# Four graph-network layers with graph convolutions, masked attention and normalisation

A Trainium2 kernel in raw Bass, and a series of changes to it. Each change is traced through the code, then its result is given.

The kernel runs four layers over 8 graphs of 1024 nodes with 128 features, keeping the node features in `keep.x_all`. `layer1` works through a list of jobs per trip: the tensor engine fills eight PSUM banks in turn, the scalar and vector engines empty them, and `filled`, `act_out` and `dve_out` count the jobs. `layer3` runs 32 steps per graph, one per row tile and head: `scores`, `row_min`, `exponential`, `turn`, `evacuate` and `attend` form a pipeline across engines, and each engine's `step` looks ahead or behind through `at`. Finished pairs of row tiles pass through `copy_sum`, `turn_out`, `finish`, `norm.pool` and `store`, while `prepare` readies the next graph through the same PSUM tile `pX`. Semaphores, some with starting credits from `CREDIT`, order the handovers.

## The inputs

The reference program's inputs, by name, type and shape:

~~~text
x: float32 [8, 1024, 128]
adj: float32 [1024, 1024]
L0_gnn_W: float32 [128, 128]
L0_gnn_b_lin: float32 [128]
L0_gnn_b: float32 [128]
L1_gnn_W1: float32 [128, 256]
L1_gnn_W2: float32 [256, 512]
L1_gnn_W3: float32 [512, 128]
L2_gnn_W1: float32 [256, 128]
L2_gnn_b1: float32 [256]
L2_gnn_g1: float32 [256]
L2_gnn_be1: float32 [256]
L2_gnn_W2: float32 [128, 256]
L2_gnn_b2: float32 [128]
L2_gnn_g2: float32 [128]
L2_gnn_be2: float32 [128]
L3_gnn_W: float32 [128, 384]
~~~

## The kernel

This version passes the check below. Parts that the changes do not touch are left out, as marked.

~~~python
from contextlib import ExitStack
import concourse.bass as bass
import concourse.mybir as mybir
F32 = mybir.dt.float32
F32R = mybir.dt.float32r
BF16 = mybir.dt.bfloat16
ALU = mybir.AluOpType
ACT = mybir.ActivationFunctionType
AX = mybir.AxisListType
P = 128
NB = 8
N = 1024
NT = N // P
C = 128
BANK = 512
HALVES = N // BANK
BC = NT * C
NEG = -1e16
NO_EDGE = -1e30
EPS = 1e-5
def as_f32(ap):
    return ap.bitcast(F32)
class Mem:
    def __init__(self, nc, ctx, tag):
        self.nc, self.ctx, self.tag = nc, ctx, tag
    def sb(self, name, shape, dt=F32):
        return self.ctx.enter_context(self.nc.sbuf_tensor(f"{self.tag}_{name}", shape, dt))
    def ps(self, name, shape, dt=F32):
        return self.ctx.enter_context(self.nc.psum_tensor(f"{self.tag}_{name}", shape, dt))
    def sem(self, name):
        return self.ctx.enter_context(self.nc.semaphore(f"{self.tag}_{name}"))
# ... lines 32 to 46 left out
        def _(sp):
            for t in range(NT):
                sp.dma_start(a_f[:, t, :], adj[t * P:(t + 1) * P, :]).then_inc(adj_in[t], 16)
            for b in range(NB):
                sp.dma_start(keep.x_all[:, b * BC:(b + 1) * BC].rearrange("p (t c) -> p t c", c=C),
                             x[b].rearrange("(t p) c -> p t c", p=P)).then_inc(x_in, 16)
            sp.wait_ge(x_in, 16 * NB)
        @block.gpsimd
        def _(pool):
            nc.gpsimd.memset(keep.ident[:], 0.0).then_inc(zeroed, 1)
            pool.wait_ge(zeroed, 1)
            nc.gpsimd.affine_select(out=keep.ident[:], in_=keep.ident[:], compare_op=ALU.not_equal, fill=1.0,
                                    base=0, pattern=[[-1, P]], channel_multiplier=1).then_inc(ident_done, 1)
        @block.vector
        def _(dve):
            dve.wait_ge(ident_done, 1)
            nc.vector.tensor_copy(keep.ident_b[:], keep.ident[:]).then_inc(ident_cast, 1)
            for t in range(NT):
                dve.wait_ge(adj_in[t], 16)
                nc.vector.tensor_tensor(a2[:, t, :], a_f[:, t, :], a_f[:, t, :], ALU.mult).then_inc(a2_done, 1)
                nc.vector.tensor_scalar(keep.neg_a[:, t, :], a_f[:, t, :], -1.0, None, ALU.mult).then_inc(a_done, 1)
        @block.tensor
        def _(pe):
            pe.wait_ge(ident_cast, 1)
            pe.wait_ge(a2_done, NT)
            for mt in range(NT):
                if mt >= 4:
                    pe.wait_ge(ev_done, mt - 3)
                for t in range(NT):
                    last = nc.tensor.transpose(pt[:, mt % 4, t * P:(t + 1) * P],
                                               a2[:, t, mt * P:(mt + 1) * P], keep.ident_b[:])
                last.then_inc(tr_done, 1)
        @block.scalar
        def _(act):
            for mt in range(NT):
                act.wait_ge(tr_done, mt + 1)
                nc.scalar.copy(keep.a2t[:, mt, :], pt[:, mt % 4, :]).then_inc(ev_done, 1)
# ... lines 84 to 110 left out
    def pool(self, nc, pool, y, out, n, slot):
        shape = [P, self.width, C]
        mean, var = self.mv[:, slot, :, 0], self.mv[:, slot, :, 1]
        pool.wait_ge(self.mv_ready, (n + 1) * self.width)
        nc.gpsimd.tensor_tensor(self.ve[:, slot, :], var, self.consts[:, 0, :], ALU.add).then_inc(self.pool_own, 1)
        nc.gpsimd.tensor_tensor(y, y, mean[:, :, None].broadcast_to(shape), ALU.subtract).then_inc(self.pool_own, 1)
        pool.wait_ge(self.pool_own, 2 + 3 * n + 2)
        nc.gpsimd.tensor_tensor(self.rstd[:, slot, :], self.ve[:, slot, :], self.consts[:, 1, :], ALU.pow).then_inc(self.pool_own, 1)
        pool.wait_ge(self.pool_own, 2 + 3 * n + 3)
        pool.sem_inc(self.pool_passed, 1)
        nc.gpsimd.tensor_tensor(out, y, self.rstd[:, slot, :, None].broadcast_to(shape), ALU.mult).then_inc(self.normed, 1)
def walk(eng, steps, lead, tail, step):
    def where(b, par, first, last):
        def at(k):
            if k < 0:
                return None if first else (b - 1, 1 - par, k + steps)
            if k >= steps:
                return None if last else (b + 1, 1 - par, k - steps)
            return b, par, k
# ... lines 130 to 142 left out
def layer0(nc, W, b_lin, b_out, keep):
    PAIRS = NT // 2
    PW = 2 * P
    PREP = 6
    STEPS = NT
    with ExitStack() as ctx:
# ... lines 149 to 174 left out
        CREDIT = {"t_done": 2, "et_ps1": 4, "et_done0": 1, "et_done1": 1, "v_ps": 2, "o_ps": 2, "y_done": 1, "x_left": 1}
        w_in = s["w_in"]
        block = ctx.enter_context(nc.Block())
        def done(eng, name, count):
            eng.wait_ge(s[name], count + CREDIT.get(name, 0))
        def free(eng, name, use):
            eng.wait_ge(s[name], use + 1)
        @block.sync
        def _(sp):
            sp.dma_start(w_f[:], W).then_inc(w_in, 16)
            sp.dma_start(bl[:], b_lin.rearrange("(p o) -> p o", o=1)).then_inc(w_in, 16)
            sp.dma_start(bo[:], b_out.rearrange("(o c) -> o c", o=1).broadcast_to([P, C])).then_inc(w_in, 16)
# ... lines 187 to 236 left out
            def step(at, st):
                if now := at(st):
                    turn(*now)
                if ahead := at(st + 3):
                    scores(*ahead)
                if (behind := at(st - 1)) and behind[2] % 2 == 1:
                    attend(behind[0], behind[1], behind[2] // 2)
                if (behind := at(st - 2)) and behind[2] % 2 == 1:
                    turn_out(behind[0], behind[1], behind[2] // 2)
                if 0 <= st < PREP and (later := at(st + STEPS)):
                    prepare(later[0], later[1], st)
# ... lines 248 to 253 left out
            def prepare(b, par, j):
                kind, n = divmod(j, 2)
                part = slice(n * BANK, (n + 1) * BANK)
                act.wait_ge(s["x_ps"], b * PREP + j + 1)
                if kind == 0:
                    nc.scalar.copy(xT[:, part], pX[:]).then_inc(s["x_left"], 1)
                elif kind == 1:
                    nc.scalar.activation(hT[:, part], pX[:], ACT.Identity, bias=bl[:]).then_inc(s["hT_done"], 1)
                    act.wait_ge(s["hT_done"], b * HALVES + n + 1)
                    nc.scalar.copy(hT_hi[par][:, part], hT[:, part]).then_inc(s["hi_done"], 1)
                else:
                    nc.scalar.copy(h_n[par][:, 4 * n:4 * n + 4, :].rearrange("p t c -> p (t c)"), pX[:]).then_inc(s["x_left"], 1)
# ... lines 266 to 269 left out
            def evacuate(b, par, st):
                if st % 2 == 0:
                    free(act, "v_ps", b * PAIRS + st // 2)
                for k in range(2):
                    done(act, f"et_ps{k}", b * STEPS + st + 1)
                    nc.scalar.copy(et[st // 2 % 2][:, 4 * k:4 * k + 4, (st % 2) * P:(st % 2 + 1) * P],
                                   pE[k][:].rearrange("p (j i) -> p j i", i=P)).then_inc(s[f"et_done{k}"], 1)
# ... lines 277 to 280 left out
            def step(at, st):
                if ahead := at(st + 1):
                    exponential(*ahead)
                if now := at(st):
                    evacuate(*now)
                if (behind := at(st - 1)) and behind[2] % 2 == 1:
                    copy_sum(behind[0], behind[1], behind[2] // 2)
                if 0 <= st < PREP and (later := at(st + STEPS)):
                    prepare(later[0], later[1], st)
# ... lines 290 to 294 left out
        def _(pool):
# ... lines 296 to 300 left out
            def take_x(b, par, first):
                if not first:
                    pool.wait_ge(s["x_ps"], (b - 1) * PREP + 2)
                    pool.wait_ge(s["xb_done"], b)
                nc.gpsimd.tensor_copy(xc[:], keep.x_all[:, bass.ds(b * BC, BC)]).then_inc(s["x_cur"], 1)
                pool.wait_ge(s["x_cur"], b + 1)
                if not first:
                    free(pool, "y_done", (b - 1) * PAIRS)
                nc.gpsimd.tensor_tensor(xb[:, par], xc[:].rearrange("p (t c) -> p t c", c=C),
                                        bo[:, None, :].broadcast_to([P, NT, C]), ALU.add).then_inc(s["xb_done"], 1)
            def step(at, st):
                if st == 0 and (later := at(STEPS)):
                    take_x(later[0], later[1], False)
                if (behind := at(st - 3)) and behind[2] % 2 == 1:
                    b, par, ib = behind[0], behind[1], behind[2] // 2
                    norm.pool(nc, pool, y[:, ib % 2], keep.x_all[:, bass.ds(b * BC + ib * PW, PW)].rearrange("p (t c) -> p t c", c=C),
                              b * PAIRS + ib, ib % 2)
# ... lines 318 to 320 left out
        def _(dve):
            def prepare(b, par, j):
                kind, n = divmod(j, 2)
                if kind == 1:
                    part = slice(n * BANK, (n + 1) * BANK)
                    dve.wait_ge(s["hi_done"], b * HALVES + n + 1)
                    nc.vector.tensor_tensor(hT_lo[par][:, part], hT[:, part], as_f32(hT_hi[par][:, part]), ALU.subtract)\
                        .then_inc(s["x_left"], 1)
            def masked(b, par, st):
                done(dve, "s_ps", b * STEPS + st + 1)
# ... lines 331 to 336 left out
            def row_min(b, par, st):
                dve.wait_ge(s["u_done"], b * STEPS + st + 1)
                dve.sem_inc(s["passed"], 1)
                nc.vector.tensor_tensor_reduce(out=e_s[:, st % 4, :], in0=e_s[:, st % 4, :], in1=t_s[:, st % 4, :],
                                               scale=1.0, scalar=3e38, op0=ALU.add, op1=ALU.min,
                                               accum_out=rmin[:, st:st + 1]).then_inc(s["l_done"], 1)
            def finish(b, par, ib):
                two = slice(2 * ib, 2 * ib + 2)
                nc.vector.reciprocal(rinv[:, two], rsum[:, two]).then_inc(s["rinv_done"], 1)
                dve.wait_ge(s["rinv_done"], b * PAIRS + ib + 1)
                done(dve, "o_ps", b * PAIRS + ib + 1)
                if ib == 0:
                    dve.wait_ge(s["xb_done"], b + 1)
                norm.wait_slot(dve, b * PAIRS + ib)
                for i2 in range(2):
                    t = 2 * ib + i2
# ... lines 353 to 356 left out
                norm.vector(nc, dve, y[:, ib % 2], b * PAIRS + ib, ib % 2)
            def step(at, st):
                if ahead := at(st + 3):
                    masked(*ahead)
                if ahead := at(st + 2):
                    row_min(*ahead)
                if ahead := at(st + 3):
                    no_edge(*ahead)
                if (behind := at(st - 2)) and behind[2] % 2 == 1:
                    finish(behind[0], behind[1], behind[2] // 2)
                if 0 <= st < PREP and (later := at(st + STEPS)):
                    prepare(later[0], later[1], st)
# ... lines 369 to 371 left out
class Order:
    def __init__(self, jobs):
        self.jobs = jobs
        self.index = {j: n for n, (j, _) in enumerate(jobs)}
        self.trip = {"p": len(jobs), "a": sum("a" in e for _, e in jobs), "d": sum("d" in e for _, e in jobs)}
    def bank(self, job):
        return self.index[job] % 8
    def count(self, who, job):
        n = self.index[job] + 1
        return n if who == "p" else sum(who in e for _, e in self.jobs[:n])
# ... lines 382 to 384 left out
def split_weights(nc, dve, pairs, sem):
    for n, (w, hi, lo) in enumerate(pairs):
        nc.vector.tensor_copy(hi, w).then_inc(sem, 1)
        dve.wait_ge(sem, 2 * n + 1)
        nc.vector.tensor_tensor(lo, w, as_f32(hi), ALU.subtract).then_inc(sem, 1)
def layer1(nc, W1, W2, W3, keep):
    H1, H2 = W1.shape[1], W2.shape[1]
    B1, B2 = H1 // P, H2 // P
    G = 2
# ... lines 394 to 412 left out
    with ExitStack() as ctx:
# ... lines 414 to 428 left out
        def bank(job):
            return ps[order.bank(job)]
        @block.sync
        def _(sp):
            sp.dma_start(w1_f[:], W1).then_inc(s["w_in"], 16)
            sp.dma_start(w2_f[:].rearrange("p (k h) -> p k h", h=H2), W2.rearrange("(k p) h -> p k h", p=P)).then_inc(s["w_in"], 16)
            sp.dma_start(w3[:], W3.rearrange("(k p) h -> p k h", p=P)).then_inc(s["w_in"], 16)
        @block.tensor
        def _(pe):
            pe.wait_ge(s["w_split"], 4)
            with pe.Fori(0, NB // G) as r:
                def emptied(job):
                    by = dict(order.jobs)[job]
                    if "d" in by:
                        pe.wait_ge(dve_out, r * dp + order.count("d", job))
                    else:
                        pe.wait_ge(act_out, r * ap + order.count("a", job))
                def free(job):
                    before = order.before(job)
                    if before:
                        emptied(before[0])
                def over_nodes(job, g, col, n):
                    free(job)
                    width = H1 if job[0] == "y2" else C
                    for t in range(NT):
                        at = t * width + col
                        for k, v in enumerate((n_hi[g], n_lo[g])):
                            last = nc.tensor.matmul(bank(job)[:], v[:, at:at + P], keep.a2t[:, t, n * BANK:(n + 1) * BANK],
                                                    start=t == 0 and k == 0, stop=t == NT - 1 and k == 1)
                    last.then_inc(filled, 1)
                def h2(g, n):
                    for q in range(B2):
# ... lines 461 to 467 left out
                        last.then_inc(filled, 1)
                def s3(g, n):
                    job = ("s3", g, n)
                    free(job)
# ... lines 472 to 475 left out
                            last = nc.tensor.matmul(bank(job)[:, t * P:(t + 1) * P], h2t[g][:, q, t * P:(t + 1) * P], w3[:, q, :],
                                                    start=q == 0, stop=q == B2 - 1)
                    last.then_inc(filled, 1)
                for g in range(G):
                    pe.wait_ge(s["x_lo"], r * G + g + 1)
                    for n in range(HALVES):
                        over_nodes(("y1", g, n), g, 0, n)
                for g in range(G):
                    for n in range(NT // 2):
                        job = ("h1", g, n)
                        free(job)
                        emptied(("y1", g, n // 2))
                        for t in (2 * n, 2 * n + 1):
# ... lines 489 to 520 left out
        def _(act):
            with act.Fori(0, NB // G) as r:
                def out(dst, job, func=ACT.Copy):
                    act.wait_ge(filled, r * pp + order.count("p", job))
                    nc.scalar.activation(dst, bank(job)[:], func).then_inc(act_out, 1)
                for job, by in order.jobs:
                    if "a" not in by:
# ... lines 528 to 538 left out
                    elif kind == "s3":
                        out(n_hi[g][:, n * BANK:(n + 1) * BANK], job)
                    elif kind == "z":
                        out(zt[:, g, n, :], job)
        @block.gpsimd
        def _(pool):
            norm.pool_init(nc, pool)
            with pool.Fori(0, NB // G) as r:
                for g in range(G):
                    for n in range(HALVES):
                        x_half = keep.x_all[:, bass.ds((r * G + g) * BC + n * BANK, BANK)].rearrange("p (t c) -> p t c", c=C)
                        norm.pool(nc, pool, y[:, n], x_half, (r * G + g) * HALVES + n, n)
        @block.vector
        def _(dve):
            dve.wait_ge(s["w_in"], 48)
            split_weights(nc, dve, ((w1_f[:], w1_hi[:], w1_lo[:]), (w2_f[:], w2_hi[:], w2_lo[:])), s["w_split"])
            with dve.Fori(0, NB // G) as r:
                def low(dst, hi, job):
                    dve.wait_ge(act_out, r * ap + order.count("a", job))
                    nc.vector.tensor_tensor(dst, bank(job)[:], as_f32(hi), ALU.subtract).then_inc(dve_out, 1)
                def low_relu(dst, hi, job):
                    dve.wait_ge(act_out, r * ap + order.count("a", job))
                    nc.vector.scalar_tensor_tensor(out=dst, in0=bank(job)[:], scalar=0.0, in1=as_f32(hi),
                                                   op0=ALU.max, op1=ALU.subtract).then_inc(dve_out, 1)
                for g in range(G):
                    x_g = keep.x_all[:, bass.ds((r * G + g) * BC, BC)]
                    nc.vector.tensor_copy(n_hi[g][:, 0:BC], x_g).then_inc(s["x_hi"], 1)
                    dve.wait_ge(s["x_hi"], r * G + g + 1)
                    nc.vector.tensor_tensor(n_lo[g][:, 0:BC], x_g, as_f32(n_hi[g][:, 0:BC]), ALU.subtract).then_inc(s["x_lo"], 1)
                for job, by in order.jobs:
                    if "d" not in by:
                        continue
                    kind, g, n = job[0], job[1], job[-1]
                    part = slice(n * BANK, (n + 1) * BANK)
                    if kind == "y1":
                        low(f_lo[g][:, part], f_hi[g][:, part], job)
                    elif kind == "h1":
# ... lines 576 to 579 left out
                    elif kind == "h2":
                        dve.wait_ge(filled, r * pp + order.count("p", job))
                        nc.vector.tensor_scalar(h2t[g][:, n, :], bank(job)[:], 0.0, None, ALU.max).then_inc(dve_out, 1)
                    elif kind == "s3":
                        low(n_lo[g][:, part], n_hi[g][:, part], job)
                    elif kind == "o":
                        x_half = keep.x_all[:, bass.ds((r * G + g) * BC + n * BANK, BANK)]
                        dve.wait_ge(filled, r * pp + order.count("p", job))
                        group = (r * G + g) * HALVES + n
                        norm.wait_slot(dve, group)
                        nc.vector.tensor_tensor(y[:, n].rearrange("p t c -> p (t c)"), bank(job)[:], x_half, ALU.add).then_inc(dve_out, 1)
                        dve.wait_ge(dve_out, r * dp + order.count("d", job))
                        norm.vector(nc, dve, y[:, n], group, n)
def layer2_graph(nc, W1, W2, keep, l2):
    with ExitStack() as ctx:
        m = Mem(nc, ctx, "l2g")
        H = W1.shape[0]
        KH = H // P
        w1, w2 = m.sb("w1", [P, KH, C]), m.sb("w2", [P, H])
        wt_f = m.sb("wt_f", [P, 2 * H])
# ... lines 600 to 612 left out
        def _(sp):
            sp.dma_start(w1[:], W1.rearrange("(k p) d -> p k d", p=P)).then_inc(s["w_in"], 16)
            sp.dma_start(w2[:], W2).then_inc(s["w_in"], 16)
        @block.gpsimd
        def _(pool):
            nc.gpsimd.memset(ones[:], 1.0).then_inc(s["init"], 1)
            nc.gpsimd.memset(expo[:], -0.5).then_inc(s["init"], 1)
            pool.wait_ge(s["init"], 2)
            pool.wait_ge(s["deg_done"], 1)
            nc.gpsimd.tensor_tensor(l2.dinv[:], deg[:], expo[:], ALU.pow).then_inc(s["dinv_done"], 1)
# ... lines 623 to 642 left out
        def _(act):
            for mt in range(NT):
                act.wait_ge(s["tr_done"], mt + 1)
                nc.scalar.activation(keep.a2t[:, mt, :], pt[:, mt % 4, :], ACT.Copy, scale=-1.0).then_inc(s["ev_done"], 1)
            act.wait_ge(s["w_ps"], 1)
            nc.scalar.copy(wt_f[:], pw[:]).then_inc(s["wt_done"], 1)
            act.wait_ge(s["pd_done"], 1)
            nc.scalar.copy(l2.dinv_all[:], pd[:].rearrange("p a b -> p (a b)")).then_inc(s["bc_done"], 1)
        @block.vector
        def _(dve):
            nc.vector.tensor_reduce(rows[:], keep.neg_a[:], axis=AX.X, op=ALU.add).then_inc(s["rows_done"], 1)
            for mt in range(NT):
                dve.wait_ge(s["ev_done"], mt + 1)
                d = keep.a2t[:, mt, mt * P:(mt + 1) * P]
                nc.vector.tensor_tensor(d, as_f32(d), keep.ident[:], ALU.add).then_inc(s["diag_done"], 1)
            dve.wait_ge(s["diag_done"], NT)
            nc.vector.tensor_reduce(cols[:], as_f32(keep.a2t[:]), axis=AX.X, op=ALU.add).then_inc(s["cols_done"], 1)
            for mt in range(NT):
                if mt >= 2:
                    dve.wait_ge(s["dd_done"], mt - 1)
                nc.vector.tensor_tensor_reduce(out=scratch[:, mt % 2, :], in0=as_f32(keep.a2t[:, mt, mt * P:(mt + 1) * P]), in1=keep.ident[:],
                                               scale=1.0, scalar=0.0, op0=ALU.mult, op1=ALU.add,
                                               accum_out=diag[:, mt:mt + 1]).then_inc(s["dd_done"], 1)
            dve.wait_ge(s["rows_done"], 1)
            dve.wait_ge(s["cols_done"], 1)
            nc.vector.scalar_tensor_tensor(out=dpart[:], in0=rows[:], scalar=-1.0, in1=cols[:], op0=ALU.mult, op1=ALU.add).then_inc(s["own"], 1)
            dve.wait_ge(s["dd_done"], NT)
            dve.wait_ge(s["own"], 1)
            nc.vector.scalar_tensor_tensor(out=deg[:], in0=dpart[:], scalar=1.0, in1=diag[:], op0=ALU.add, op1=ALU.subtract).then_inc(s["deg_done"], 1)
            dve.wait_ge(s["dinv_done"], 1)
            for t in range(NT):
# ... lines 674 to 676 left out
def layer2_hidden(nc, b1, keep, l2):
    G, KH = 2, 2
# ... lines 679 to 685 left out
    with ExitStack() as ctx:
# ... lines 687 to 695 left out
        def bank(job):
            return ps[order.bank(job)]
        @block.sync
        def _(sp):
            for k in range(KH):
                sp.dma_start(b_s[:, k:k + 1], b1[k * P:(k + 1) * P].rearrange("(p o) -> p o", o=1)).then_inc(s["b_in"], 16)
        @block.tensor
        def _(pe):
            with pe.Fori(0, NB // G) as r:
                def emptied(job):
                    if "d" in dict(order.jobs)[job]:
                        pe.wait_ge(dve_out, r * dp + order.count("d", job))
                    else:
                        pe.wait_ge(act_out, r * ap + order.count("a", job))
                for g in range(G):
                    pe.wait_ge(s["x_lo"], r * G + g + 1)
                    for n in range(HALVES):
                        job = ("agg", g, n)
# ... lines 714 to 730 left out
        def _(act):
            act.wait_ge(s["b_in"], 16 * KH)
            with act.Fori(0, NB // G) as r:
                for job, by in jobs:
                    g, n = job[1], job[-1]
                    part = slice(n * BANK, (n + 1) * BANK)
                    if job[0] == "agg":
                        act.wait_ge(s["agg_done"], r * dp + order.count("d", job))
                        nc.scalar.copy(a_hi[g][:, part], agg[g][:, part]).then_inc(act_out, 1)
                    else:
                        act.wait_ge(filled, r * pp + order.count("p", job))
                        act.sem_inc(s["passed"], 1)
                        nc.scalar.activation(l2.hT[:, job[2], bass.ds((r * G + g) * N + n * BANK, BANK)], bank(job)[:],
                                             ACT.Identity, bias=b_s[:, job[2]:job[2] + 1]).then_inc(act_out, 1)
        @block.vector
        def _(dve):
            with dve.Fori(0, NB // G) as r:
# ... lines 748 to 755 left out
                for job, by in jobs:
# ... lines 757 to 763 left out
                    else:
                        k = job[2]
                        dve.wait_ge(act_out, r * ap + order.count("a", job))
                        nc.vector.bn_stats(l2.stats[:, k, bass.ds(((r * G + g) * HALVES + n) * 6, 6)],
                                           l2.hT[:, k, bass.ds((r * G + g) * N + n * BANK, BANK)]).then_inc(s["stats"], 1)
def batch_norm_terms(nc, dve, stats, g, be, t, sems, k, done):
    own, var_ready, rstd_ready = sems
    nc.vector.bn_aggr(t["mv"][:, k, :], stats).then_inc(own, 1)
# ... lines 772 to 777 left out
    dve.wait_ge(own, 3 * k + 3)
    nc.vector.tensor_tensor(t["shift"][:, k:k + 1], be, t["mean_s"][:, k:k + 1], ALU.subtract).then_inc(done, 1)
def norm_tiles(m, count):
    t = {n: m.sb(f"bn_{n}", [P, count]) for n in ("ve", "rstd", "scale", "mean_s", "shift", "expo")}
    t["mv"] = m.sb("bn_mv", [P, count, 2])
    return t
def layer2_output(nc, g1, be1, b2, g2, be2, keep, l2):
    KH, H = 2, 2 * P
    with ExitStack() as ctx:
# ... lines 787 to 804 left out
        def _(sp):
            for i, v in enumerate((g1, be1)):
                for k in range(KH):
                    sp.dma_start(gb1[:, i, k:k + 1], v[k * P:(k + 1) * P].rearrange("(p o) -> p o", o=1)).then_inc(s["w_in"], 16)
            for k, v in enumerate((b2, g2, be2)):
                sp.dma_start(gb2[:, k:k + 1], v.rearrange("(p o) -> p o", o=1)).then_inc(s["w_in"], 16)
# ... lines 811 to 869 left out
        def _(dve):
# ... lines 871 to 874 left out
            with dve.Fori(0, NB // 2) as r:
                b = 2 * r
                for g in range(2):
                    dve.wait_ge(s["r_done"], (b + g + 1) * KH)
                    nc.vector.tensor_copy(r_hi[:, g], r_f[:, g]).then_inc(s["r_hi"], 1)
                    dve.wait_ge(s["r_hi"], b + g + 1)
                    nc.vector.tensor_tensor(r_lo[:, g], r_f[:, g], as_f32(r_hi[:, g]), ALU.subtract).then_inc(s["r_lo"], 1)
                for g in range(2):
                    dve.wait_ge(s["o_done"], b + g + 1)
                    for n in range(HALVES):
                        nc.vector.bn_stats(stats2[:, bass.ds(((b + g) * HALVES + n) * 6, 6)],
                                           oT[:, bass.ds((b + g) * N + n * BANK, BANK)]).then_inc(s["stats"], 1)
            dve.wait_ge(s["stats"], NB * HALVES)
            batch_norm_terms(nc, dve, stats2[:], gb2[:, 1:2], gb2[:, 2:3], t2, (s["own2"], s["var2"], s["rstd2"]), 0, s["bn2"])
            with dve.Fori(0, NB // 2) as r:
                b = 2 * r
                for g in range(2):
                    x_g = keep.x_all[:, bass.ds((b + g) * BC, BC)]
                    dve.wait_ge(s["z_ps"], b + g + 1)
                    norm.wait_slot(dve, b + g)
                    nc.vector.tensor_tensor(y[:, g].rearrange("p t c -> p (t c)"), flat(pz[g]), x_g, ALU.add).then_inc(s["y_done"], 1)
                    dve.wait_ge(s["y_done"], b + g + 1)
                    norm.vector(nc, dve, y[:, g], b + g, g)
def layer2(nc, W1, b1, g1, be1, W2, b2, g2, be2, keep):
    H = W1.shape[0]
# ... lines 900 to 910 left out
def layer3(nc, W, keep, out):
    NH, HD = 4, 32
    PAIRS = NT // 2
    STEPS = NT * NH
    PW = 2 * P
    SCALE = float(HD) ** -0.5
    X, K, V, Q = range(4)
    PREP = {9: (X, 0), 10: (X, 1), 11: (K, 0), 12: (K, 1), 17: (V, 0), 18: (V, 1), 19: (Q, 0), 20: (Q, 1)}
    ORDER = list(PREP.values())
    NP = len(ORDER)
    BOTH = range(1, STEPS, 4)
    ATTEND = {0: [0], 1: [1], 2: [2], 3: [3], 4: [4], 5: [5], 6: [6, 7]}
    LOADS = 16 * 4 * NH
    with ExitStack() as ctx:
        m = Mem(nc, ctx, "l3")
        w = m.sb("w", [P, 3 * C])
        has_edge = m.sb("has_edge", [P, 3, NT])
# ... lines 928 to 947 left out
        CREDIT = {"l_done": 2, "et_ps1": 4, "et_done0": 1, "et_done1": 1, "v_ps": 2, "oT_done": 1, "o_ps": 2, "x_left": 1}
        block = ctx.enter_context(nc.Block())
        def done(eng, name, count):
            eng.wait_ge(s[name], count + CREDIT.get(name, 0))
        def free(eng, name, use):
            eng.wait_ge(s[name], use + 1)
        @block.sync
        def _(sp):
            sp.dma_start(w[:, 0:2 * C], W[:, 0:2 * C]).then_inc(s["out_done0"], 16)
            sp.dma_start(w[:, 2 * C:3 * C], W[:, 2 * C:3 * C]).then_inc(s["out_done1"], 16)
            def stack_k(b, par):
                done(sp, "x_left", b * NP + ORDER.index((K, 1)) + 1)
                for g in range(4):
                    for h in range(NH):
                        sp.dma_start(as_f32(k4[par][g * HD:(g + 1) * HD, h, :]),
                                     as_f32((hi_s, lo_s)[g % 2][h * HD:(h + 1) * HD, :])).then_inc(s["k_in"], 16)
            def stack_q(b, half):
                part = slice(half * BANK, (half + 1) * BANK)
                for g in range(4):
                    for h in range(NH):
                        sp.dma_start(as_f32(q4[g * HD:(g + 1) * HD, h, part]),
                                     as_f32((hi_s, lo_s)[g // 2][h * HD:(h + 1) * HD, part])).then_inc(s[f"q_in{half}"], 16)
            def store(b, v):
                norm.wait_done(sp, b * PAIRS + v)
                sp.sem_inc(s["sp_passed"], 1)
                sp.dma_start(out[bass.ds(b, 1), v * PW:(v + 1) * PW, :].rearrange("o (t p) c -> p (o t) c", p=P), y[:, v % 2])\
                    .then_inc(s[f"out_done{v % 2}"], 16)
            def step(at, st):
                if (behind := at(st - 12)) and behind[2] % 8 == 7:
                    store(behind[0], behind[2] // 8)
                if st == 13 and (later := at(st + STEPS)):
                    stack_k(later[0], later[1])
                if st == 21 and (later := at(st + STEPS)):
                    done(sp, "x_left", later[0] * NP + NP)
                    sp.sem_inc(s["sp_passed"], 1)
                    done(sp, "s_ps", (later[0] - 1) * STEPS + STEPS // 2)
                    stack_q(later[0], 0)
                if st == STEPS - 1 and (later := at(st + STEPS)):
                    done(sp, "s_ps", later[0] * STEPS)
                    stack_q(later[0], 1)
            stack_k(0, 0)
            done(sp, "x_left", NP)
            stack_q(0, 0)
            stack_q(0, 1)
            walk(sp, STEPS, 0, 12, step)
            for k in range(2):
                sp.wait_ge(s[f"out_done{k}"], 16 * (NB * PAIRS // 2 + 1))
        @block.gpsimd
        def _(pool):
            for name, n in CREDIT.items():
                for _ in range(n):
                    pool.sem_inc(s[name], 1)
            norm.pool_init(nc, pool)
            def take_x(b, par, first):
                if not first:
                    pool.wait_ge(s["v_ps"], (b - 1) * PAIRS + CREDIT["v_ps"])
                nc.gpsimd.tensor_copy(v_n[par][:].rearrange("p t c -> p (t c)"), keep.x_all[:, bass.ds(b * BC, BC)]).then_inc(s["x_cur"], 1)
            def step(at, st):
                if st == 8 and (later := at(STEPS)):
                    take_x(later[0], later[1], False)
                if (behind := at(st - 11)) and behind[2] % 8 == 7:
                    n, v = behind[0] * PAIRS + behind[2] // 8, behind[2] // 8
                    norm.pool(nc, pool, y[:, v % 2], y[:, v % 2], n, v % 2)
            take_x(0, 0, True)
            walk(pool, STEPS, 0, 11, step)
        @block.tensor
        def _(pe):
            def prepare(b, par, kind, n):
                j = ORDER.index((kind, n))
                if j == 0:
                    pe.wait_ge(s["x_cur"], b + 1)
                free(pe, "x_left", b * NP + j)
                turned = (b - 1) * PAIRS + list(PREP)[j] // 8 - 1
                if not isinstance(turned, int) or turned > 0:
                    pe.wait_ge(s["turned_left"], turned)
                if kind == X:
                    for t in range(4):
                        last = nc.tensor.transpose(pX[:, t * P:(t + 1) * P], v_n[par][:, 4 * n + t, :], keep.ident[:])
                elif kind == V:
                    for t in range(4):
                        at = (4 * n + t) * P
# ... lines 1029 to 1033 left out
            def turn(b, par, st):
                pe.wait_ge(s["e_done"], b * STEPS + st + 1)
                for k in range(2):
                    free(pe, f"et_done{k}", b * STEPS + st)
# ... lines 1038 to 1065 left out
                    last.then_inc(s["v_ps"], 1)
            def turn_out(b, par, ib):
                done(pe, "oT_done", b * PAIRS + ib + 1)
                if not (isinstance(b, int) and b == 0 and ib == 0):
                    pe.wait_ge(s["turned_left"], b * PAIRS + ib)
                last_graph = isinstance(b, int) and b == NB - 1
                done(pe, "x_left", (b + 1) * NP + (0 if last_graph else sum(st < 8 * ib + 16 for st in PREP)))
                for i2 in range(2):
                    last = nc.tensor.transpose(pX[:, i2 * P:(i2 + 1) * P], oT[:, ib % 2, i2 * P:(i2 + 1) * P], keep.ident[:])
                last.then_inc(s["o_ps"], 1)
            def step(at, st):
                if now := at(st):
                    turn(*now)
                if ahead := at(st + 3):
                    scores(*ahead)
                if (behind := at(st - 9)) and behind[2] % 8 == 7:
                    turn_out(behind[0], behind[1], behind[2] // 8)
                if (behind := at(st - 8)) and behind[2] % 8 in ATTEND:
                    attend(behind[0], behind[1], behind[2] // 8, ATTEND[behind[2] % 8])
                if st in PREP and (later := at(st + STEPS)):
                    prepare(later[0], later[1], *PREP[st])
            pe.wait_ge(s["out_done0"], 16)
            pe.wait_ge(s["out_done1"], 16)
            for kind, n in ORDER:
                prepare(0, 0, kind, n)
            walk(pe, STEPS, 3, 9, step)
        @block.scalar
        def _(act):
            def prepare(b, par, kind, n):
                part = slice(n * BANK, (n + 1) * BANK)
                if (kind, n) == (K, 0):
                    if not (isinstance(b, int) and b == 0):
                        act.wait_ge(s["q_in1"], LOADS * b)
                if (kind, n) == (Q, 0):
                    act.wait_ge(s["k_in"], LOADS * (b + 1))
                act.wait_ge(s["x_ps"], b * NP + ORDER.index((kind, n)) + 1)
                if kind == X:
                    nc.scalar.copy(xT[:, part], pX[:]).then_inc(s["x_left"], 1)
                elif kind == V:
                    nc.scalar.copy(v_n[par][:, 4 * n:4 * n + 4, :].rearrange("p t c -> p (t c)"), pX[:]).then_inc(s["x_left"], 1)
                else:
                    nc.scalar.activation(hi_s[:, part], pX[:], ACT.Copy, scale=-SCALE if kind == Q else 1.0).then_inc(s["hi_done"], 1)
            def exponential(b, par, st):
                act.wait_ge(s["l_done"], b * STEPS + st + 1 + CREDIT["l_done"])
                nc.scalar.activation(e_s[:, st % 4, :], e_s[:, st % 4, :], ACT.Exp, bias=rmin[:, st:st + 1], scale=-1.0,
                                     accum_out=rsum[:, st // 8, st % 2, st % 8 // 2:st % 8 // 2 + 1]).then_inc(s["e_done"], 1)
            def evacuate(b, par, st):
                ib, h, i2 = st // 8, st % 8 // 2, st % 2
                if st % 8 == 0:
                    free(act, "v_ps", b * PAIRS + ib)
                done(act, "et_ps0", b * STEPS + st + 1)
                nc.scalar.copy(et[ib % 2][:, h, 0:4, i2 * P:(i2 + 1) * P], pE[0][:].rearrange("p (j i) -> p j i", i=P))\
                    .then_inc(s["et_done0"], 1)
                if st in BOTH:
                    done(act, "et_ps1", b * STEPS + st + 1)
                    nc.scalar.copy(et[ib % 2][:, h, 4:8, i2 * P:(i2 + 1) * P], pE[1][:].rearrange("p (j i) -> p j i", i=P))\
                        .then_inc(s["et_done1"], 1)
            def copy_sum(b, par, ib):
                done(act, "v_ps", b * PAIRS + ib + 1)
                free(act, "o_ps", b * PAIRS + ib)
                nc.scalar.copy(oT[:, ib % 2, :], pV[:]).then_inc(s["oT_done"], 1)
            def step(at, st):
                if ahead := at(st + 1):
                    exponential(*ahead)
                if now := at(st):
                    evacuate(*now)
                if (behind := at(st - 8)) and behind[2] % 8 == 7:
                    copy_sum(behind[0], behind[1], behind[2] // 8)
                if st in PREP and (later := at(st + STEPS)):
                    prepare(later[0], later[1], *PREP[st])
            for kind, n in ORDER:
                prepare(0, 0, kind, n)
            walk(act, STEPS, 1, 8, step)
        @block.vector
        def _(dve):
            def prepare(b, par, kind, n):
                if kind in (K, Q):
                    part = slice(n * BANK, (n + 1) * BANK)
                    dve.wait_ge(s["hi_done"], b * 4 + 2 * (kind == Q) + n + 1)
                    nc.vector.scalar_tensor_tensor(out=lo_s[:, part], in0=pX[:], scalar=-SCALE if kind == Q else 1.0,
                                                   in1=as_f32(hi_s[:, part]), op0=ALU.mult, op1=ALU.subtract).then_inc(s["x_left"], 1)
            nc.vector.tensor_scalar(keep.neg_a[:], keep.neg_a[:], 0.0, -NO_EDGE, ALU.is_equal, ALU.mult).then_inc(s["penalty"], 1)
            dve.wait_ge(s["penalty"], 1)
# ... lines 1149 to 1151 left out
            dve.wait_ge(s["any1"], 1)
            nc.vector.reciprocal(has_edge[:, 1, :], has_edge[:, 0, :]).then_inc(s["any2"], 1)
            dve.wait_ge(s["any2"], 1)
            nc.vector.tensor_tensor(has_edge[:, 2, :], has_edge[:, 0, :], has_edge[:, 1, :], ALU.mult).then_inc(s["any3"], 1)
            dve.wait_ge(s["any3"], 1)
            def row_min(b, par, st):
# ... lines 1158 to 1161 left out
                nc.vector.tensor_tensor_reduce(out=e_s[:, st % 4, :], in0=pS[st % 2][:].rearrange("p a b -> p (a b)"),
                                               in1=keep.neg_a[:, 2 * ib + i2, :], scale=1.0, scalar=3e38, op0=ALU.add, op1=ALU.min,
                                               accum_out=rmin[:, st:st + 1]).then_inc(s["l_done"], 1)
            def evacuate(b, par, st):
                ib, h, i2 = st // 8, st % 8 // 2, st % 2
                if st % 8 == 0:
                    free(dve, "v_ps", b * PAIRS + ib)
                done(dve, "et_ps1", b * STEPS + st + 1)
                nc.vector.tensor_copy(et[ib % 2][:, h, 4:8, i2 * P:(i2 + 1) * P], pE[1][:].rearrange("p (j i) -> p j i", i=P))\
                    .then_inc(s["et_done1"], 1)
            def finish(b, par, v):
                n, slot = b * PAIRS + v, v % 2
                two = slice(2 * v, 2 * v + 2)
                nc.vector.reciprocal(rinv[:, slot], rsum[:, v]).then_inc(s["rinv0"], 1)
                dve.wait_ge(s["rinv0"], n + 1)
                nc.vector.tensor_tensor(rinv[:, slot], rinv[:, slot], has_edge[:, 2, two, None].broadcast_to([P, 2, NH]), ALU.mult)\
                    .then_inc(s["rinv1"], 1)
                dve.wait_ge(s["rinv1"], n + 1)
                done(dve, "o_ps", n + 1)
                norm.wait_slot(dve, n)
                dve.wait_ge(s[f"out_done{slot}"], 16 * (b * (PAIRS // 2) + v // 2 + 1))
                for i2 in range(2):
                    nc.vector.tensor_tensor(y[:, slot, i2, :].rearrange("p (h d) -> p h d", d=HD),
                                            pX[:, i2 * P:(i2 + 1) * P].rearrange("p (h d) -> p h d", d=HD),
                                            rinv[:, slot, i2, :, None].broadcast_to([P, NH, HD]), ALU.mult)\
                        .then_inc(s["turned_left" if i2 else "scaled"], 1)
                dve.wait_ge(s["turned_left"], n + 1)
                y_two = y[:, slot].rearrange("p t c -> p (t c)")
                nc.vector.tensor_tensor(y_two, y_two, keep.x_all[:, bass.ds(b * BC + v * PW, PW)], ALU.add).then_inc(s["y_done"], 1)
                dve.wait_ge(s["y_done"], n + 1)
                norm.vector(nc, dve, y[:, slot], n, slot)
            def step(at, st):
                if ahead := at(st + 2):
                    row_min(*ahead)
                if st not in BOTH and (now := at(st)):
                    evacuate(*now)
                if (behind := at(st - 10)) and behind[2] % 8 == 7:
                    finish(behind[0], behind[1], behind[2] // 8)
                if st in PREP and (later := at(st + STEPS)):
                    prepare(later[0], later[1], *PREP[st])
            for kind, n in ORDER:
# ... lines 1203 to 1220 left out
_INS = ["x", "adj", "L0_gnn_W", "L0_gnn_b_lin", "L0_gnn_b", "L1_gnn_W1", "L1_gnn_W2", "L1_gnn_W3", "L2_gnn_W1", "L2_gnn_b1",
        "L2_gnn_g1", "L2_gnn_be1", "L2_gnn_W2", "L2_gnn_b2", "L2_gnn_g2", "L2_gnn_be2", "L3_gnn_W"]
def kernel(**inputs):
# ... lines 1224 to 1228 left out
    for name in _INS:
        a = np.ascontiguousarray(inputs[name])
        arrays[f"in_{name}"] = a
        args.append(nc.dram_tensor(f"in_{name}", a.shape, mybir.dt.from_np(a.dtype), kind="ExternalInput").ap())
    args.append(nc.dram_tensor("out_x", (NB, N, C), F32, kind="ExternalOutput").ap())
# ... lines 1234 to 1236 left out
~~~

## The check

Each version is built for the chip and then run in the instruction-level simulator with its race detector on. The run must end, and the outputs must be finite and agree with the reference within bounds. A version can fail by a data race (a PSUM bank conflict among them), a semaphore race, a deadlock, NaN or inf, wrong values, a read of memory that it has not written, or a refusal by the build. The simulator fills memory that was never written with NaN and refuses most reads of bytes that still belong to an earlier tile.

## Change 1, to the kernel above

~~~diff
--- before.py
+++ after.py
@@ -918,7 +918,6 @@
     PREP = {9: (X, 0), 10: (X, 1), 11: (K, 0), 12: (K, 1), 17: (V, 0), 18: (V, 1), 19: (Q, 0), 20: (Q, 1)}
     ORDER = list(PREP.values())
     NP = len(ORDER)
-    BOTH = range(1, STEPS, 4)
     ATTEND = {0: [0], 1: [1], 2: [2], 3: [3], 4: [4], 5: [5], 6: [6, 7]}
     LOADS = 16 * 4 * NH
     with ExitStack() as ctx:
@@ -1017,9 +1016,6 @@
                 if j == 0:
                     pe.wait_ge(s["x_cur"], b + 1)
                 free(pe, "x_left", b * NP + j)
-                turned = (b - 1) * PAIRS + list(PREP)[j] // 8 - 1
-                if not isinstance(turned, int) or turned > 0:
-                    pe.wait_ge(s["turned_left"], turned)
                 if kind == X:
                     for t in range(4):
                         last = nc.tensor.transpose(pX[:, t * P:(t + 1) * P], v_n[par][:, 4 * n + t, :], keep.ident[:])
@@ -1116,10 +1112,6 @@
                 done(act, "et_ps0", b * STEPS + st + 1)
                 nc.scalar.copy(et[ib % 2][:, h, 0:4, i2 * P:(i2 + 1) * P], pE[0][:].rearrange("p (j i) -> p j i", i=P))\
                     .then_inc(s["et_done0"], 1)
-                if st in BOTH:
-                    done(act, "et_ps1", b * STEPS + st + 1)
-                    nc.scalar.copy(et[ib % 2][:, h, 4:8, i2 * P:(i2 + 1) * P], pE[1][:].rearrange("p (j i) -> p j i", i=P))\
-                        .then_inc(s["et_done1"], 1)
             def copy_sum(b, par, ib):
                 done(act, "v_ps", b * PAIRS + ib + 1)
                 free(act, "o_ps", b * PAIRS + ib)
@@ -1193,7 +1185,7 @@
             def step(at, st):
                 if ahead := at(st + 2):
                     row_min(*ahead)
-                if st not in BOTH and (now := at(st)):
+                if now := at(st):
                     evacuate(*now)
                 if (behind := at(st - 10)) and behind[2] % 8 == 7:
                     finish(behind[0], behind[1], behind[2] // 8)
~~~

The change gives every `pE[1]` evacuation in `layer3` to the vector engine's `evacuate` and drops the wait on `turned_left` from the tensor engine's `prepare`. Two things are to be checked: whether `finish` has read `pX` before a later `prepare` writes into it, and whether `evacuate` on the vector engine meets `et_ps1` at every step without a circular wait.

In tensor step 16 `turn_out` transposes pair 0 into `pX` and increments `o_ps`; `finish` reads those columns in vector step 17. In tensor step 17 `prepare` for graph 1 runs `(V, 0)`, which fills the same `pX` for the scalar copy into `v_n[par]`. Its wait `free(pe, "x_left", b * NP + j)` asks for 8 + 4 + 1 = 13, and `turn_out` already awaited 13 in step 16. `finish` never adds to `x_left`; it adds to `turned_left`, whose wait was deleted. `turn` in step 17 looks back only to the evacuation of step 16, one vector step before `finish`.

At the second place, `evacuate` awaits `et_ps1` from `turn` of its own step. `turn` needs `e_done`, and `exponential` needs `row_min`, issued two vector steps earlier, so no circle closes.

The tensor write of `(V, 0)` and the vector read in `finish` therefore meet unordered on one bank. The Trainium skill, "PSUM — Partial Sum Buffer", calls that a collision; pair 0 can also be overwritten before it is read.

Verdict: it fails with a data race.

Result: the version failed with a data race.

~~~text
PsumBankConflict: PSUM bank conflict (core 0): DVE READ(l3_pX) and the earlier PE WRITE(l3_pX) both use PSUM bank 7, partitions 0-31, and nothing orders them: the earlier instruction is PE instruction #4194 and engine DVE is only synchronized with PE instructions through #4184. Two engines may not access one 2048-byte PSUM bank within the same 32-partition quadrant at the same time, reads included and whether or not their bytes overlap (here partitions 0-127 on PE and 0-127 on DVE): the bank is one single-ported RAM per partition and the hardware does not arbitrate. On trn2 the NEFF runs to completion and NRT reports TRAINIUM_NC_ERROR_TYPE_PSUM_COLLISION (NRT_EXEC_COMPLETED_WITH_ERR, code 1004), a colliding read can return corrupted data and a colliding Activation or DVE write is mostly dropped; measured for every pairing of a PE write, an Activation read or write and a DVE read or write in one block, clean across quadrants and across banks. Order the two with a semaphore wait, or put them on different banks. (neuron-cc's scheduler fences such pairs, in a pass concourse does not run; Tile serializes the accesses to each PSUM bank.)
[cut]
~~~

## Change 2, to the kernel above

~~~diff
--- before.py
+++ after.py
@@ -918,7 +918,6 @@
     PREP = {9: (X, 0), 10: (X, 1), 11: (K, 0), 12: (K, 1), 17: (V, 0), 18: (V, 1), 19: (Q, 0), 20: (Q, 1)}
     ORDER = list(PREP.values())
     NP = len(ORDER)
-    BOTH = range(1, STEPS, 4)
     ATTEND = {0: [0], 1: [1], 2: [2], 3: [3], 4: [4], 5: [5], 6: [6, 7]}
     LOADS = 16 * 4 * NH
     with ExitStack() as ctx:
@@ -1116,10 +1115,6 @@
                 done(act, "et_ps0", b * STEPS + st + 1)
                 nc.scalar.copy(et[ib % 2][:, h, 0:4, i2 * P:(i2 + 1) * P], pE[0][:].rearrange("p (j i) -> p j i", i=P))\
                     .then_inc(s["et_done0"], 1)
-                if st in BOTH:
-                    done(act, "et_ps1", b * STEPS + st + 1)
-                    nc.scalar.copy(et[ib % 2][:, h, 4:8, i2 * P:(i2 + 1) * P], pE[1][:].rearrange("p (j i) -> p j i", i=P))\
-                        .then_inc(s["et_done1"], 1)
             def copy_sum(b, par, ib):
                 done(act, "v_ps", b * PAIRS + ib + 1)
                 free(act, "o_ps", b * PAIRS + ib)
@@ -1193,7 +1188,7 @@
             def step(at, st):
                 if ahead := at(st + 2):
                     row_min(*ahead)
-                if st not in BOTH and (now := at(st)):
+                if now := at(st):
                     evacuate(*now)
                 if (behind := at(st - 10)) and behind[2] % 8 == 7:
                     finish(behind[0], behind[1], behind[2] // 8)
~~~

The change removes `BOTH`, so that in `layer3` the vector engine copies `pE[1]` into `et` at every step and the scalar engine copies only `pE[0]`. Two things are to be checked: whether the vector engine's wait on `et_ps1` at every step closes no cycle with `row_min` and `finish`, and whether its writes to `et` follow `attend`'s last reads through `v_ps`.

Vector step `st` issues `row_min` for `st + 2`, then `evacuate` for `st`, then `finish`. `evacuate` awaits `et_ps1` from `turn(st)`, which needs `e_done` from `exponential(st)`, which needs `l_done` from `row_min(st)`, issued in vector step `st - 2`. `finish` falls in steps 17, 25, 33 and 41, all formerly in `BOTH`, so `evacuate` now stands before it. On the tensor queue `turn(17)` is issued ahead of `prepare` for `(V, 0)`, which awaits `turned_left` of 1. The chain runs `turn(17)`, `evacuate(17)`, `finish`, `prepare`, and has no edge back.

A pair's first vector write comes at `st % 8 == 0`, behind `free(dve, "v_ps", b * PAIRS + ib)`. With two credits that value means the pairs through `ib - 2` are attended, and that pair was the previous user of `et[ib % 2]`. `v_ps` is attached to a matmul of `attend`, and the Trainium skill, "TensorE: Matmul & The Clock Gate", states that matmuls complete in program order. The pair's other seven writes queue behind the same wait, so no read is overtaken.

Verdict: it passes the check.

Result: the version passed the check.

## Change 3, on top of change 2

~~~diff
--- before.py
+++ after.py
@@ -1130,7 +1130,7 @@
                     prepare(later[0], later[1], *PREP[st])
             for kind, n in ORDER:
                 prepare(0, 0, kind, n)
-            walk(act, STEPS, 1, 8, step)
+            walk(act, STEPS, 1, 2, step)
         @block.vector
         def _(dve):
             def prepare(b, par, kind, n):
@@ -1167,7 +1167,7 @@
             def finish(b, par, v):
                 n, slot = b * PAIRS + v, v % 2
                 two = slice(2 * v, 2 * v + 2)
-                nc.vector.reciprocal(rinv[:, slot], rsum[:, v]).then_inc(s["rinv0"], 1)
+                nc.vector.reciprocal(rinv[:, slot], rsum[:, slot]).then_inc(s["rinv0"], 1)
                 dve.wait_ge(s["rinv0"], n + 1)
                 nc.vector.tensor_tensor(rinv[:, slot], rinv[:, slot], has_edge[:, 2, two, None].broadcast_to([P, 2, NH]), ALU.mult)\
                     .then_inc(s["rinv1"], 1)
~~~

The change shortens the scalar engine's tail in `layer3`'s `walk` from 8 steps to 2, and lets `finish` read `rsum[:, slot]` in place of `rsum[:, v]`. Two things are to be checked: whether the tail still reaches `copy_sum` for the last pair, so that `oT_done` gets its full count, and whether `rsum[:, slot]` holds the sums that `exponential` wrote for pair `v`.

`copy_sum` runs when `at(st - 8)` gives a step that is 7 modulo 8, so the last pair's stands at step 39. A tail of 2 ends at 33. In the last graph `oT_done` then stops at 31 plus 1 credit, while `turn_out` awaits 32 + 1. That is a deadlock, but it lies behind all 32 steps of graph 7.

`exponential` writes plane `st // 8` of `rsum`, one plane per pair, four in all. With `slot = v % 2`, `finish` for pair 2 reads plane 0, although its sums lie in plane 2. That `finish` falls in vector step 33, which is step 1 of the next graph. In its step 1 the scalar engine issues `exponential(2)`, which writes `rsum[:, 0, 0, 1:2]`, one of the eight elements read.

The vector engine's `evacuate(1)` awaited `turn(1)`, which awaited `exponential(1)` and `evacuate(0)` of scalar step 0 and nothing later on that queue. `exponential(2)` needs just `row_min(2)`, issued in vector step 0, and the reciprocal comes before the `o_ps` wait. Read and write are unordered, first at pair 2 of graph 0 and so ahead of the tail: a data race on `rsum`.

Verdict: it fails with a data race.

Result: the version failed with a data race.

~~~text
RaceCondition: Single-core race (core 0)
READ(l3_rsum) without proper synchronization with prior op WRITE(l3_rsum) which is Activation instruction #617, but this READ is only synchronized with Activation instructions through #616.
Prior Instruction I-8853 : ACT Activation wait:S[l3_l_done]>=R[Activation_tmp_8850] out=[dt.float32@l3_e_s_set+2048:[[4096, 128], [1, 1024]], dt.float32@l3_rsum_set+1:[[32, 128], [1, 1]]] in=[dt.float32@l3_e_s_set+2048:[[4096, 128], [1, 1024]], dt.float32@l3_rmin_set+2:[[32, 128], [1, 1]], -1, 0] func=ActivationFunctionType.Exp  update:S[l3_e_done]++1
Current Instruction I-9835 : DVE Reciprocal out=[dt.float32@l3_rinv_set:[[16, 128], [1, 8]]] in=[dt.float32@l3_rsum_set:[[32, 128], [1, 8]]]  update:S[l3_rinv0]++1
~~~

## Change 4, to the kernel above

This one passes the check and is taken as given; a later change starts from it.

~~~diff
--- before.py
+++ after.py
@@ -436,17 +436,20 @@
         @block.tensor
         def _(pe):
             pe.wait_ge(s["w_split"], 4)
+            pe.wait_ge(act_out, ap)
+            pe.wait_ge(dve_out, dp)
             with pe.Fori(0, NB // G) as r:
-                def emptied(job):
-                    by = dict(order.jobs)[job]
-                    if "d" in by:
-                        pe.wait_ge(dve_out, r * dp + order.count("d", job))
+                def emptied(job, trips=1):
+                    if "d" in dict(order.jobs)[job]:
+                        pe.wait_ge(dve_out, (r + trips) * dp + order.count("d", job))
                     else:
-                        pe.wait_ge(act_out, r * ap + order.count("a", job))
+                        pe.wait_ge(act_out, (r + trips) * ap + order.count("a", job))
                 def free(job):
                     before = order.before(job)
                     if before:
                         emptied(before[0])
+                    else:
+                        emptied(jobs[order.index[job] - 8][0], trips=0)
                 def over_nodes(job, g, col, n):
                     free(job)
                     width = H1 if job[0] == "y2" else C
@@ -479,7 +482,7 @@
                 for g in range(G):
                     pe.wait_ge(s["x_lo"], r * G + g + 1)
                     for n in range(HALVES):
-                        over_nodes(("y1", g, n), g, 0, n)
+                        over_nodes(("y1", g, n), g, BC, n)
                 for g in range(G):
                     for n in range(NT // 2):
                         job = ("h1", g, n)
@@ -542,6 +545,9 @@
                         out(zt[:, g, n, :], job)
         @block.gpsimd
         def _(pool):
+            for name, trip in (("act_out", ap), ("dve_out", dp)):
+                for _ in range(trip):
+                    pool.sem_inc(s[name], 1)
             norm.pool_init(nc, pool)
             with pool.Fori(0, NB // G) as r:
                 for g in range(G):
@@ -552,20 +558,23 @@
         def _(dve):
             dve.wait_ge(s["w_in"], 48)
             split_weights(nc, dve, ((w1_f[:], w1_hi[:], w1_lo[:]), (w2_f[:], w2_hi[:], w2_lo[:])), s["w_split"])
-            with dve.Fori(0, NB // G) as r:
+            def split_x(b, g):
+                x_g, part = keep.x_all[:, bass.ds(b * BC, BC)], slice(BC, 2 * BC)
+                nc.vector.tensor_copy(n_hi[g][:, part], x_g).then_inc(s["x_hi"], 1)
+                dve.wait_ge(s["x_hi"], b + 1)
+                nc.vector.tensor_tensor(n_lo[g][:, part], x_g, as_f32(n_hi[g][:, part]), ALU.subtract).then_inc(s["x_lo"], 1)
+            def trip(r, last):
                 def low(dst, hi, job):
-                    dve.wait_ge(act_out, r * ap + order.count("a", job))
+                    dve.wait_ge(act_out, (r + 1) * ap + order.count("a", job))
                     nc.vector.tensor_tensor(dst, bank(job)[:], as_f32(hi), ALU.subtract).then_inc(dve_out, 1)
                 def low_relu(dst, hi, job):
-                    dve.wait_ge(act_out, r * ap + order.count("a", job))
+                    dve.wait_ge(act_out, (r + 1) * ap + order.count("a", job))
                     nc.vector.scalar_tensor_tensor(out=dst, in0=bank(job)[:], scalar=0.0, in1=as_f32(hi),
                                                    op0=ALU.max, op1=ALU.subtract).then_inc(dve_out, 1)
-                for g in range(G):
-                    x_g = keep.x_all[:, bass.ds((r * G + g) * BC, BC)]
-                    nc.vector.tensor_copy(n_hi[g][:, 0:BC], x_g).then_inc(s["x_hi"], 1)
-                    dve.wait_ge(s["x_hi"], r * G + g + 1)
-                    nc.vector.tensor_tensor(n_lo[g][:, 0:BC], x_g, as_f32(n_hi[g][:, 0:BC]), ALU.subtract).then_inc(s["x_lo"], 1)
                 for job, by in order.jobs:
+                    if job == ("s3", 0, 1) and not last:
+                        for g in range(G):
+                            split_x((r + 1) * G + g, g)
                     if "d" not in by:
                         continue
                     kind, g, n = job[0], job[1], job[-1]
@@ -588,8 +597,13 @@
                         group = (r * G + g) * HALVES + n
                         norm.wait_slot(dve, group)
                         nc.vector.tensor_tensor(y[:, n].rearrange("p t c -> p (t c)"), bank(job)[:], x_half, ALU.add).then_inc(dve_out, 1)
-                        dve.wait_ge(dve_out, r * dp + order.count("d", job))
+                        dve.wait_ge(dve_out, (r + 1) * dp + order.count("d", job))
                         norm.vector(nc, dve, y[:, n], group, n)
+            for g in range(G):
+                split_x(g, g)
+            with dve.Fori(0, NB // G - 1) as r:
+                trip(r, False)
+            trip(NB // G - 1, True)
 def layer2_graph(nc, W1, W2, keep, l2):
     with ExitStack() as ctx:
         m = Mem(nc, ctx, "l2g")
~~~

## Change 5, on top of change 4

~~~diff
--- before.py
+++ after.py
@@ -436,8 +436,6 @@
         @block.tensor
         def _(pe):
             pe.wait_ge(s["w_split"], 4)
-            pe.wait_ge(act_out, ap)
-            pe.wait_ge(dve_out, dp)
             with pe.Fori(0, NB // G) as r:
                 def emptied(job, trips=1):
                     if "d" in dict(order.jobs)[job]:
~~~

The change removes the tensor engine's two waits, before the `layer1` loop, for the credits that the gpsimd engine adds to `act_out` and `dve_out`. Two things are to be checked: whether those credits are ordered before the scalar and vector engines' own increments of the same semaphores, and whether each value awaited in `free` and `emptied` still identifies the job that emptied the bank.

The gpsimd engine adds `ap` credits to `act_out` with `pool.sem_inc(s[name], 1)`. The scalar engine adds its own increments in `out`, after a wait on `filled` alone. In the version it starts from, the tensor engine filled nothing until `act_out` held `ap`, so every scalar increment followed every credit. Now the `y1` jobs meet these semaphores only in `free`, whose `jobs[order.index[job] - 8]` names one of the last eight of the list with `trips=0`. In trip 0 that is a count of no more than `ap`. The tensor engine can fill a `y1` job on part of the credits, and the scalar engine then increments while gpsimd is still counting.

A later wait for v, v at most `ap`, is met by v credits, or by v - 1 credits and one scalar increment. The value no longer identifies its source, which is a semaphore race on `act_out`.

A chip would not be harmed: gpsimd adds at most `ap`, so a wait for `ap` + c still needs c scalar increments in queue order, and smaller waits guard banks the loop has not yet used. The check fails the ambiguity all the same.

Verdict: it fails with a semaphore race.

Result: the version failed with a semaphore race.

~~~text
SemaphoreRace: Activation (I-3449) increments semaphore 155:l1_act_out from 36 to 37 and is not ordered after PE (I-2816)'s wait for it >= 34, which can be met by Pool (I-3627) (incremented it to 34) and also by this update: on hardware the wait may pass after either.
~~~

## Change 6, on top of change 2

~~~diff
--- before.py
+++ after.py
@@ -1068,7 +1068,7 @@
                 if not (isinstance(b, int) and b == 0 and ib == 0):
                     pe.wait_ge(s["turned_left"], b * PAIRS + ib)
                 last_graph = isinstance(b, int) and b == NB - 1
-                done(pe, "x_left", (b + 1) * NP + (0 if last_graph else sum(st < 8 * ib + 16 for st in PREP)))
+                done(pe, "x_left", (b + 1) * NP + (0 if last_graph else sum(st < 8 * ib + 8 for st in PREP)))
                 for i2 in range(2):
                     last = nc.tensor.transpose(pX[:, i2 * P:(i2 + 1) * P], oT[:, ib % 2, i2 * P:(i2 + 1) * P], keep.ident[:])
                 last.then_inc(s["o_ps"], 1)
~~~

The change lowers the `x_left` count that `turn_out` awaits in `layer3`, counting the `PREP` steps below `8 * ib + 8` in place of `8 * ib + 16`. Two things are to be checked: whether the scalar engine's reads of `pX` in `prepare` are ordered before `turn_out` writes it, and whether the vector engine's reads of `pX` into `lo_s` are ordered before that write.

The counted `PREP` steps fall from 4 to 0 for pair 0 and from 8 to 4 for pair 1; pairs 2 and 3 keep 8. Each `prepare` job j awaits `x_left` of `b * NP + j + 1` with one credit, so all earlier jobs' `pX` reads are already covered. Only `(K, 1)` of step 12 is open when `turn_out` runs in tensor step 16, and only `(Q, 1)` of step 20 in step 24. The scalar reads into `hi_s` are issued in scalar steps 12 and 20. Before `turn_out`, `turn` in the same tensor step awaits `e_done` from `exponential(16)` or `exponential(24)`, issued in scalar steps 15 and 23. The Trainium skill, "PSUM — Partial Sum Buffer", gives these queues as strict FIFO, so the reads come first.

The vector reads into `lo_s` are issued in vector steps 12 and 20. `turn(16)` also awaits `et_done1` of 17, one credit and sixteen vector evacuations, the last in step 15; `turn(24)` awaits 25, the last in step 23. Both evacuations stand behind the `lo_s` reads in the vector FIFO, so `turn_out` writes `pX` after them.

Verdict: it passes the check.

Result: the version passed the check.
